# A change to a kernel

A Trainium2 kernel in Tile for eight cores. Each change is traced through the code before it is run; then its result is given, and at the end why.

## The inputs

From the reference program:

~~~python
kernel_name = 'mk_audio_tower_d1_tok_audfeat512_r4_466a31'
~~~

The reference program's inputs, by name, type and shape, before any split over the cores:

~~~text
x: bfloat16 [8, 750, 128]
L0_tok_W1: bfloat16 [128, 512]
L0_tok_b1: bfloat16 [512]
L0_tok_W2: bfloat16 [512, 512]
L0_tok_b2: bfloat16 [512]
L0_tok_W3: bfloat16 [512, 1]
L0_tok_b3: bfloat16 [1]
L0_attn_norm_w: bfloat16 [1, 1, 128]
L0_attn_w_qkv: bfloat16 [128, 1536]
L0_attn_mem_kv: bfloat16 [2, 8, 64, 8]
L0_attn_w_out: bfloat16 [512, 128]
L0_attn_b_out: bfloat16 [128]
L0_attn_out_norm_w: bfloat16 [1, 1, 128]
L0_ffn_switch_w: bfloat16 [16, 128]
L0_ffn_switch_b: bfloat16 [16]
L0_ffn_expert_w: bfloat16 [16, 128, 128]
L0_ffn_expert_b: bfloat16 [16, 128]
~~~

## The kernel

This version passes the check below. Parts that the changes do not touch are left out, as marked.

~~~python
import numpy as np
import ml_dtypes
import concourse.bass as bass
import concourse.tile as tile
from concourse import mybir
from concourse.libnrt import PhysicalAddress, get_dma_mask_from_physical, logical_to_physical_core_id
F32 = mybir.dt.float32
BF16 = mybir.dt.bfloat16
AF = mybir.ActivationFunctionType
OP = mybir.AluOpType
AX = mybir.AxisListType
T, C, H, G, E = 750, 128, 512, 375, 16
NJ, NI, P = 6, 3, 125
CAP = 225.0
LN2 = float(np.log(2.0))
ALL = ("core_a", "core_b", "hbm")
ENG = 8
FOLD = 5
def _to_rank0(arm):
    dst = logical_to_physical_core_id(arm.logical - arm.logical % 8, arm.node_id_4, trn_type="TRN2")
    free = get_dma_mask_from_physical(arm.pa.phys, dst)
    engines = [e for e in range(16) if free >> e & 1][-ENG:]
    assert len(engines) == ENG and dst // 8 == arm.pa.phys // 8
    return PhysicalAddress.from_phys(dst), sum(1 << e for e in engines)
def input_shard_spec():
    return {"x": (ALL, None, None)}
def _consts():
    bf = ml_dtypes.bfloat16
    k = np.arange(128)
    ident = np.eye(128)
    tstrict = (k[:, None] < k[None, :]).astype(np.float64)
    tincl = (k[:, None] <= k[None, :]).astype(np.float64)
    e8t = np.stack([(2 * m + k[:, None] // 64 == np.arange(8)[None, :]) for m in range(4)], axis=1).reshape(128, 32)
    e8 = np.zeros((128, 512))
    e8[0:8] = np.arange(512)[None, :] // 64 == np.arange(8)[:, None]
    ones = np.ones((128, 128))
    rev = np.broadcast_to(np.concatenate([15.0 - np.arange(E), 3.0 - np.arange(E) // 4]), (128, 2 * E))
    tok = FOLD * (k % (P // FOLD)) + k // (P // FOLD)
    tperm = (tok[:, None] < tok[None, :]).astype(np.float64)
    cb = np.concatenate([tstrict, tincl, ones, ones / 128.0, 8.0 * e8t, e8, rev, -ident, tperm], axis=1).astype(bf)
    r = np.arange(8)
    before = (r[None, :, None] < r[:, None, None]) * np.ones((1, 1, 128))
    return ident.astype(bf), cb, before.astype(np.float32).reshape(64, 128)
def kernel(tc, ins, outs):
    nc = tc.nc
    x = ins["x"]
    out = outs[0]
    idn, cbn, befn = _consts()
    id_d = nc.inline_tensor(idn, name="cid")
    cb_d = nc.inline_tensor(cbn, name="cbf")
    bef_d = nc.inline_tensor(befn, name="cbef")
    ET = mybir.EngineType
    order = {ET.PE, ET.Activation, ET.DVE, ET.SP}
    with tc.sbuf_pool(name="const", bufs=1) as cp, tc.sbuf_pool(name="work", bufs=1) as wp, tc.manual_schedule(engines=order):
        def sb(shape, dt, name):
            return wp.tile(shape, dt, name=name)
        nc.scalar.preload_act_table_set("gelu_and_others")
        xs = cp.tile([P, NJ, C], BF16, name="xs")
        nc.sync.dma_start(out=xs[:], in_=x[0].rearrange("(p j) c -> p j c", j=NJ))
        identt = cp.tile([128, 128], BF16, name="identt")
        nc.scalar.dma_start(out=identt[:], in_=id_d[:])
        ident = identt[:]
        w1 = cp.tile([C, H], BF16, name="w1")
        nc.sync.dma_start(out=w1[:], in_=ins["L0_tok_W1"][:])
        b1r = cp.tile([4, 128], BF16, name="b1r")
        nc.scalar.dma_start(out=b1r[:], in_=ins["L0_tok_b1"].rearrange("(a b) -> a b", a=4))
        w2 = cp.tile([128, 4, H], BF16, name="w2")
        w2v = ins["L0_tok_W2"].rearrange("(k p) n -> p k n", p=128)
        nc.sync.dma_start(out=w2[:, 0:2], in_=w2v[:, 0:2])
        smA = cp.tile([8, 128], BF16, name="smA")
        nc.scalar.dma_start(out=smA[0:4], in_=ins["L0_tok_b2"].rearrange("(a b) -> a b", a=4))
        nc.sync.dma_start(out=smA[4:8], in_=ins["L0_tok_W3"].rearrange("(a b) o -> a (b o)", a=4))
        nc.sync.dma_start(out=w2[:, 2:4], in_=w2v[:, 2:4])
        warm = sb([128, 512], BF16, "warm")
        nc.vector.memset(warm[:], 0.0)
        xsh = cp.tile([P, 1, C], BF16, name="xsh")
        nc.vector.memset(xsh[:], 0.0)
        nc.gpsimd.dma_start(out=xsh[0:P - 1], in_=x[0, NJ:].rearrange("(p j) c -> p j c", j=NJ)[:, 0:1])
        cb = cp.tile([128, cbn.shape[1]], BF16, name="cb")
        nc.sync.dma_start(out=cb[:], in_=cb_d[:])
        smB = cp.tile([17, 128], BF16, name="smB")
        nc.gpsimd.dma_start(out=smB[0:1], in_=ins["L0_attn_norm_w"][0])
        nc.gpsimd.dma_start(out=smB[1:17], in_=ins["L0_ffn_switch_w"][:])
        b3 = cp.tile([P, 1], BF16, name="b3")
        nc.gpsimd.dma_start(out=b3[:], in_=ins["L0_tok_b3"].rearrange("(a o) -> a o", a=1).broadcast_to([P, 1]))
        wqkv = cp.tile([C, 1536], BF16, name="wqkv")
        nc.sync.dma_start(out=wqkv[:], in_=ins["L0_attn_w_qkv"][:])
        mem = cp.tile([128, 2, 4, 8], BF16, name="mem")
        nc.gpsimd.dma_start(out=mem[:], in_=ins["L0_attn_mem_kv"].rearrange("t (m h) c n -> (h c) t m n", h=2))
        wout = cp.tile([128, 4, C], BF16, name="wout")
        nc.sync.dma_start(out=wout[:], in_=ins["L0_attn_w_out"].rearrange("(m p) o -> p m o", p=128))
        wob = cp.tile([128, C], BF16, name="wob")
        nc.gpsimd.dma_start(out=wob[:], in_=ins["L0_attn_out_norm_w"][0].broadcast_to([128, C]))
        bout = cp.tile([128, C], BF16, name="bout")
        sbias = cp.tile([128, E], BF16, name="sbias")
        eb = cp.tile([128, C], BF16, name="eb")
        for t in (bout, sbias, eb):
            nc.vector.memset(t[:], 0.0)
        nc.gpsimd.dma_start(out=bout[0:1], in_=ins["L0_attn_b_out"].rearrange("(a o) -> a o", a=1))
        nc.gpsimd.dma_start(out=sbias[0:1], in_=ins["L0_ffn_switch_b"].rearrange("(a o) -> a o", a=1))
        nc.gpsimd.dma_start(out=eb[0:E], in_=ins["L0_ffn_expert_b"][:])
        ew = cp.tile([128, E, C], BF16, name="ew")
        nc.sync.dma_start(out=ew[:], in_=ins["L0_ffn_expert_w"].rearrange("e f d -> f e d"))
        pid = nc.sync.partition_id()
        bef = cp.tile([128, 128], F32, name="bef")
        nc.vector.memset(bef[:], 0.0)
        nc.sync.dma_start(out=bef[0:8], in_=bef_d[bass.ds(pid * 8, 8), :])
        tstr = cb[:, 0:128]
        tinc = cb[:, 128:256]
        ones = cb[:, 256:384]
        ones128 = cb[:, 384:512]
        e8t = cb[:, 512:544].rearrange("p (m h) -> p m h", m=4)
        e8 = cb[:, 544:1056]
        rev2 = cb[0:P, 1056:1088].rearrange("p (a e) -> p a e", a=2)
        rev = cb[0:P, 1056:1072]
        nident = cb[:, 1088:1216]
        tperm = cb[:, 1216:1344]
        ngv = sb([P, G], F32, "ngv")
        nc.gpsimd.iota(ngv[:], pattern=[[-P, NI], [-1, FOLD], [-FOLD, P // FOLD]], base=0, channel_multiplier=0, allow_small_or_imprecise_dtypes=True)
        tstr_f = sb([P, P], F32, "tstr_f")
        ones375_f = sb([P, P], F32, "ones375_f")
        nc.gpsimd.memset(ones375_f[:], 1.0 / 375.0)
        nc.gpsimd.tensor_copy(out=tstr_f[:], in_=tstr[0:P, 0:P])
        hb3 = sb([P, 1], F32, "hb3")
        nc.gpsimd.tensor_scalar(out=hb3[:], in0=b3[:], scalar1=0.5, scalar2=None, op0=OP.mult)
        eps5 = sb([P, 1], F32, "eps5")
        nc.gpsimd.memset(eps5[:], 1e-5)
        onej = sb([P, NJ], F32, "onej")
        nc.gpsimd.memset(onej[:], 1.0)
        xn = sb([128, 384], BF16, "xn")
        nc.gpsimd.memset(xn[:], 0.0)
        mvp = sb([128, 4, 128], BF16, "mvp")
        nc.gpsimd.memset(mvp[:], 0.0)
        nc.gpsimd.tensor_copy(out=mvp[:, :, 119:127], in_=mem[:, 1])
        bd = sb([128, 4, 128], BF16, "bd")
        nc.gpsimd.memset(bd[:], 0.0)
        nqT = sb([128, G], BF16, "nqT")
        nc.gpsimd.memset(nqT[:], 0.0)
        rqA = sb([128, G], BF16, "rqA")
        nc.gpsimd.memset(rqA[:], 0.0)
        rqB = sb([128, G], BF16, "rqB")
        nc.gpsimd.memset(rqB[:], 0.0)
        every = [sb([P // FOLD, 8, FOLD, C], BF16, "every%d" % i) for i in range(NI)]
        ekT = sb([128, 4, 384], BF16, "ekT")
        nc.gpsimd.memset(ekT[:], 0.0)
        bow = sb([128, C], BF16, "bow")
        nc.gpsimd.tensor_tensor(out=bow[:], in0=bout[:], in1=wob[:], op=OP.mult)
        call = sb([128, E], F32, "call")
        nc.gpsimd.memset(call[:], 0.0)
        ohT = sb([128, NI, 128], BF16, "ohT")
        nc.gpsimd.memset(ohT[:], 0.0)
        xT = sb([C, NJ, P], BF16, "xT")
        b1T = sb([128, 4], F32, "b1T")
        b2T = sb([128, 4], F32, "b2T")
        w3T = sb([128, 4], BF16, "w3T")
        swT = sb([128, 16], BF16, "swT")
        nw = sb([128, 1], F32, "nw")
        h1 = sb([128, 4, 2, G], BF16, "h1")
        h2 = sb([128, 4, 2, G], BF16, "h2")
        xneg = sb([P, C], BF16, "xneg")
        xc = sb([P, NJ + 1, C], BF16, "xc")
        xcneg = sb([P, NJ, C], BF16, "xcneg")
        ewT = sb([128, E, C], BF16, "ewT")
        mu = sb([P, NJ], F32, "mu")
        mu7 = sb([P, 1], F32, "mu7")
        wq2 = sb([C, 1536], BF16, "wq2")
        h2v = h2[:].rearrange("h k s q -> h k (s q)")
        th = sb([P, NJ], F32, "th")
        with tc.psum_pool(name="ps1", bufs=1, reuse_waits="tile") as pp:
            wps = pp.tile([128, 2, 512], F32, name="wps", tag="l1", bufs=3)
            def fill(n, w=512):
                for _ in range(n):
                    nc.tensor.matmul(wps[:, 0, 0:w], lhsT=warm[:, 0:128], rhs=warm[:, 0:w], start=True, stop=True)
            fill(5)
            xps = [pp.tile([C, 3, 128], BF16, name="xps%d" % s, tag="sm", bufs=2) for s in range(2)]
            for j in range(NJ):
                nc.tensor.transpose(xps[j // 3][:, j % 3, 0:P], xs[:, j, :], ident[0:P, 0:P])
            nc.vector.tensor_copy(out=xT[:, 0:3], in_=xps[0][:, :, 0:P])
            nc.scalar.copy(out=xT[:, 3:6], in_=xps[1][:, :, 0:P])
            fill(1, 256)
            xTf = xT[:].rearrange("c j p -> c (j p)")
            hps_ = {}
            def l1(m):
                hp = pp.tile([128, 2, 512], F32, name="hp", tag="l1", bufs=3)
                for s in range(2):
                    if m == 0 and s == 1:
                        sps = pp.tile([128, 8], BF16, name="sps", tag="sm", bufs=2)
                        nc.tensor.transpose(sps[:, 0:4], b1r[:], ident[0:4, 0:4])
                        nc.vector.tensor_copy(out=b1T[:], in_=sps[:, 0:4])
                    nc.tensor.matmul(hp[:, s, 0:G], lhsT=w1[:, m * 128:(m + 1) * 128], rhs=xTf[:, s * G:(s + 1) * G], start=True, stop=True)
                nc.scalar.activation(out=h1[:, m], in_=hp[:, :, 0:G], func=AF.Gelu, bias=b1T[:, m:m + 1])
            def l2(m, ks):
                if m not in hps_:
                    hps_[m] = pp.tile([128, 2, 512], F32, name="hq%d" % m, tag="l1", bufs=3)
                for k in ks:
                    for s in range(2):
                        nc.tensor.matmul(hps_[m][:, s, 0:G], lhsT=w2[:, k, m * 128:(m + 1) * 128], rhs=h1[:, k, s], start=(k == 0), stop=(k == 3))
            def g2(m):
                nc.scalar.activation(out=h2[:, m], in_=hps_[m][:, :, 0:G], func=AF.Gelu, bias=b2T[:, m:m + 1])
            l1(0)
            l1(1)
            spt = pp.tile([128, 8], BF16, name="spt", tag="sm", bufs=2)
            nc.tensor.transpose(spt[:], smA[:], ident[0:8, 0:8])
            nc.vector.tensor_copy(out=b2T[:], in_=spt[:, 0:4])
            nc.vector.tensor_copy(out=w3T[:], in_=spt[:, 4:8])
            nc.vector.tensor_reduce(out=mu[:], in_=xs[:], axis=AX.X, op=OP.add)
            nc.vector.tensor_scalar(out=mu[:], in0=mu[:], scalar1=1.0 / C, scalar2=None, op0=OP.mult)
            for j in range(NJ):
                nc.vector.tensor_scalar(out=xc[:, j], in0=xs[:, j], scalar1=mu[:, j:j + 1], scalar2=None, op0=OP.subtract)
            nc.vector.tensor_reduce(out=mu7[:], in_=xsh[:], axis=AX.X, op=OP.add)
            nc.vector.tensor_scalar(out=mu7[:], in0=mu7[:], scalar1=1.0 / C, scalar2=None, op0=OP.mult)
            nc.vector.tensor_scalar(out=xc[:, NJ], in0=xsh[:, 0], scalar1=mu7[:], scalar2=None, op0=OP.subtract)
            nc.vector.tensor_scalar(out=xcneg[:], in0=xc[:, 1:], scalar1=-1.0, scalar2=None, op0=OP.mult)
            nc.vector.tensor_scalar(out=xneg[:], in0=xsh[:, 0], scalar1=-1.0, scalar2=None, op0=OP.mult)
            l1(2)
            l1(3)
            l2(0, [0, 1, 2])
            spb = pp.tile([128, 32], BF16, name="spb", tag="sm", bufs=2)
            l2(1, [0, 1])
            l2(0, [3])
            g2(0)
            l2(1, [2, 3])
            g2(1)
            l2(2, [0, 1, 2, 3])
            g2(2)
            nc.tensor.transpose(spb[:, 0:17], smB[:], ident[0:17, 0:17])
            nc.vector.tensor_copy(out=swT[:], in_=spb[:, 1:17])
            nc.vector.tensor_copy(out=nw[:], in_=spb[:, 0:1])
            nc.vector.tensor_scalar(out=wq2[:], in0=wqkv[:], scalar1=nw[:], scalar2=None, op0=OP.mult)
            l2(3, [0, 1, 2, 3])
            g2(3)
            lp = pp.tile([P, NJ], F32, name="lp", tag="l1", bufs=3)
            def logit(k):
                for j in range(NJ):
                    nc.tensor.matmul(lp[:, j:j + 1], lhsT=h2v[:, k, j * P:(j + 1) * P], rhs=w3T[:, k:k + 1],
                                     start=(k == 0 and j == 0), stop=(k == 3), skip_group_check=True)
            logit(0)
            logit(1)
            logit(2)
            logit(3)
            nc.scalar.activation(out=th[:], in_=lp[:], func=AF.Tanh, bias=hb3[:], scale=0.5)
            nc.scalar.preload_act_table_set("natural_log_exp_and_others")
        pfx = sb([P, NJ], F32, "pfx")
        cs = sb([P, NJ], F32, "cs")
        rt = sb([P, 1], F32, "rt")
        fb = sb([P, NJ, G], BF16, "fb")
        fd = sb([P, NJ, G], BF16, "fd")
        hn = sb([P, NI, C], F32, "hn")
        sq = sb([128, G], BF16, "sq")
# ... lines 250 to 262 left out
        with tc.psum_pool(name="ps2", bufs=1, reuse_waits="tile") as pp:
            def bank(b, shape, dt=F32, name="t"):
                return pp.tile(shape, dt, name=name, tag="b%d" % b)
            def fill2(b, n):
                ft = bank(b, [128, 512], name="ft")
                for _ in range(n):
                    nc.tensor.matmul(ft[:], lhsT=warm[:, 0:128], rhs=warm[:], start=True, stop=True)
            tps8 = [bank(b, [128, 8, C], BF16, name="etp%d" % b) for b in (6, 7)]
            def etr(h):
                for q in range(8):
                    nc.tensor.transpose(tps8[h][:, q], ew[:, h * 8 + q], ident)
            def eev(h):
                nc.vector.tensor_copy(out=ewT[:, h * 8:h * 8 + 8], in_=tps8[h][:])
            fill2(5, 3)
            nc.vector.tensor_tensor_scan(out=pfx[:], data0=onej[:], data1=th[:], initial=0.0, op0=OP.add, op1=OP.add)
            tot = bank(2, [P, 2], name="tot")
            op_ = bank(4, [P, 2], name="op_")
            nc.tensor.matmul(tot[:, 0:1], lhsT=ones375_f[:], rhs=pfx[:, NJ - 1:NJ], start=True, stop=True)
            nc.tensor.matmul(op_[:, 0:1], lhsT=tstr_f[:], rhs=pfx[:, NJ - 1:NJ], start=True, stop=True)
            etr(0)
            fill2(5, 1)
            etr(1)
            nc.vector.reciprocal(out=rt[:], in_=tot[:, 0:1])
            nc.vector.tensor_scalar(out=cs[:], in0=pfx[:], scalar1=op_[:, 0:1], scalar2=rt[:], op0=OP.add, op1=OP.mult)
            hps = bank(3, [128, 512], name="hps")
            ffs = {}
            for j in (0, 2, 4):
                ffs[j] = sb([P, G], BF16, "ff%d" % j)
                nc.scalar.activation(out=ffs[j][:], in_=ngv[:], func=AF.Relu, bias=cs[:, j:j + 1])
            for n, j in enumerate((1, 0, 3, 2, 5, 4)):
                if j % 2:
                    ff = sb([P, G], BF16, "ff%d" % j)
                    nc.vector.tensor_scalar(out=ff[:], in0=ngv[:], scalar1=cs[:, j:j + 1], scalar2=1.0, op0=OP.add, op1=OP.min)
                    nc.vector.tensor_scalar(out=fb[:, j], in0=ff[:], scalar1=0.0, scalar2=None, op0=OP.max)
                else:
                    nc.vector.tensor_scalar(out=fb[:, j], in0=ffs[j][:], scalar1=1.0, scalar2=None, op0=OP.min)
                if j in (0, 2):
                    nc.gpsimd.tensor_tensor(out=fd[:, j + 1], in0=fb[:, j + 1], in1=fb[:, j], op=OP.subtract)
                nc.tensor.matmul(hps[:, 0:G], lhsT=xc[:, j], rhs=fb[:, j], start=(n == 0), stop=False)
                nc.tensor.matmul(hps[:, 0:G], lhsT=xcneg[:, j], rhs=fb[:, j], start=False, stop=(n == NJ - 1))
            hnp = bank(5, [P, 512], name="hnp")
            vps = [bank((4, 6, 7)[i], [128, 128], name="vps%d" % i) for i in range(NI)]
            nc.scalar.copy(out=ewT[:, 0:8], in_=tps8[0][:])
            eev(1)
            for j in (2, 4, 5):
                nc.vector.tensor_tensor(out=fd[:, j], in0=fb[:, j], in1=fb[:, j - 1], op=OP.subtract)
            nats = []
            vt2 = bank(2, [128, 512], name="vt2")
            for m in range(4):
                nc.tensor.matmul(vt2[:, m * 128:(m + 1) * 128], lhsT=mvp[:, m], rhs=ident, start=(m == 0), stop=False, skip_group_check=True)
            for f, j, r in ((fb, 0, xs[:, 0]), (fb, 5, xneg[:]), (fd, 1, xs[:, 1]), (fd, 3, xs[:, 3]), (fd, 2, xs[:, 2]), (fd, 4, xs[:, 4]), (fd, 5, xs[:, 5])):
                for i in range(NI):
                    nats.append((hnp[:, i * 128:(i + 1) * 128], f[:, j, i * P:(i + 1) * P], r))
            def nat(n):
                for _ in range(n):
                    st, sp = len(nats) == 21, len(nats) <= 3
                    o, l, r = nats.pop(0)
                    nc.tensor.matmul(o, lhsT=l, rhs=r, start=st, stop=sp, skip_group_check=True)
            def ln_sq(i):
                c = slice(i * P, (i + 1) * P)
                nc.scalar.activation(out=sq[:, c], in_=hps[:, c], func=AF.Square)
                nc.tensor.matmul(vps[i][:, 0:P], lhsT=ones128, rhs=sq[:, c], start=True, stop=True)
            def ln_ln(i):
                c = slice(i * P, (i + 1) * P)
                nc.scalar.activation(out=lnv[:, c], in_=vps[i][:, 0:P], func=AF.Ln, scale=float(2.0 ** 40))
            def ln_rs(i):
                c = slice(i * P, (i + 1) * P)
                nc.scalar.activation(out=rs[:, c], in_=lnv[:, c], func=AF.Exp, scale=-0.5, bias=20.0 * LN2)
                nc.vector.scalar_tensor_tensor(out=xn[:, c], in0=rs[:, c], scalar=float(np.sqrt(128e29)), in1=hps[:, c], op0=OP.min, op1=OP.mult)
            qts = []
            def qnat(i):
                qt = bank((0, 1, 4)[i], [P, 512], name="qt%d" % i)
                nc.tensor.matmul(qt[:], lhsT=xn[:, i * P:(i + 1) * P], rhs=wq2[:, 0:512], start=True, stop=True)
                qts.append(qt)
            def qmax(i):
                nc.vector.tensor_reduce(out=negq[:, i], in_=qts[i][:].rearrange("p (h d) -> p h d", h=8), axis=AX.X, op=OP.max, negate=True)
            vts = [bank((7, 6)[t], [128, 512], name="vt%d" % t) for t in (0, 1)] + [vt2]
            def vnat(t):
                nc.tensor.matmul(vts[t][:], lhsT=xn[:, t * 128:(t + 1) * 128], rhs=wq2[:, 1024:1536], start=(t < 2), stop=True, skip_group_check=True)
            def vcopy(t):
                nc.scalar.copy(out=vb[:, t], in_=vts[t][:])
            nat(4)
            ln_sq(0)
# ... lines 346 to 355 left out
            ln_rs(2)
            nc.scalar.copy(out=hn[:].rearrange("p i c -> p (i c)"), in_=hnp[:, 0:384])
            qnat(0)
            qnat(1)
# ... lines 360 to 366 left out
            KB = (5, 2, 6, 3)
            kts = {}
            def kmat(m):
                kt = bank(KB[m], [128, 512], name="kt%d" % m)
                nc.tensor.matmul(kt[:, 0:G], lhsT=wq2[:, 512 + m * 128:512 + (m + 1) * 128], rhs=xn[:, 0:G], start=True, stop=True)
                nc.tensor.matmul(kt[:, G:G + 8], lhsT=ident, rhs=mem[:, 0, m], start=True, stop=True)
                kts[m] = kt
            qTs = {}
            def qmat(m):
                qT = bank((1, 4, 0, 7)[m], [128, 512], name="qT%d" % m)
                qTs[m] = qT
                nc.tensor.matmul(qT[:, 0:G], lhsT=wq2[:, m * 128:(m + 1) * 128], rhs=xn[:, 0:G], start=True, stop=True)
            nqp = bank(5, [8, NI, 128], BF16, name="nqp")
            def qsub(m):
                nc.tensor.matmul(qTs[m][:, 0:G], lhsT=e8[:, m * 128:(m + 1) * 128], rhs=nqT[:], start=False, stop=True, skip_group_check=True)
            def nqt(i):
                nc.tensor.transpose(nqp[:, i, 0:P], negq[:, i], ident[0:P, 0:P])
# ... lines 384 to 400 left out
            def kmax(m):
                nc.vector.tensor_reduce(out=negk[:, m:m + 1], in_=kts[m][:, 0:G + 8], axis=AX.X, op=OP.max, negate=True)
            def kexp(m):
                nc.scalar.activation(out=ekT[:, m, 0:G + 8], in_=kts[m][:, 0:G + 8], func=AF.Exp, bias=negk[:, m:m + 1], accum_out=ksum[:, m:m + 1])
            tps = {}
            def ktr(m):
                tps[m] = bank(KB[m], [128, 3, 128], BF16, name="ktp%d" % m)
                for t in range(3):
                    nc.tensor.transpose(tps[m][:, t], ekT[:, m, t * 128:(t + 1) * 128], ident)
            def kev(m):
                nc.vector.tensor_copy(out=ek[:, m], in_=tps[m][:])
# ... lines 412 to 415 left out
            def qexp(m):
                nc.scalar.activation(out=eq[:, m], in_=qTs[m][:, 0:G], func=AF.Exp)
# ... lines 418 to 423 left out
            def qsum(m):
                a = m // 2
                if m % 2:
                    sns[a] = bank((1, 0)[a], [P, NI, 4], name="sn%d" % a)
                for i in range(NI):
                    nc.tensor.matmul(sns[a][:, i], lhsT=eq[:, m, i * P:(i + 1) * P], rhs=e8t[:, m, 4 * a:4 * a + 4],
                                     start=(m % 2 == 1 and i == 0), stop=(m % 2 == 0), skip_group_check=True)
            def qrec(a):
                with nc.allow_low_precision("softmax weights are bf16"):
                    nc.vector.reciprocal(out=rqn[:, :, 4 * a:4 * a + 4], in_=sns[a][:])
            def qrt(a):
                rqp = bank((1, 0)[a], [4, NI, 128], BF16, name="rqp%d" % a)
                for i in range(NI):
                    nc.tensor.transpose(rqp[:, i, 0:P], rqn[:, i, 4 * a:4 * a + 4], ident[0:P, 0:P])
                nc.vector.tensor_copy(out=rqs[a][0:4].rearrange("h (i p) -> h i p", i=NI), in_=rqp[:, :, 0:P])
            rbs = {}
            def rbm(m):
                rb = bank({3: 7, 2: 3, 1: 4, 0: 0}[m], [128, 512], name="rb%d" % m)
                rbs[m] = rb
                nc.tensor.matmul(rb[:, 0:G], lhsT=e8[:, (m % 2) * 128:(m % 2 + 1) * 128], rhs=rqs[m // 2][:], start=True, stop=True)
            def qnm(m):
                nc.vector.tensor_tensor(out=qn[:, m], in0=rbs[m][:, 0:G], in1=eq[:, m], op=OP.mult)
# ... lines 446 to 455 left out
            kev(3)
            fill2(7, 1)
            qrt(1)
            qsum(1)
# ... lines 460 to 465 left out
            ktr(1)
            nc.scalar.copy(out=ek[:, 1], in_=tps[1][:])
            qrt(0)
            rbm(2)
            qnm(2)
            ktr(0)
            nc.scalar.copy(out=ek[:, 0], in_=tps[0][:])
            nc.vector.reciprocal(out=rk[:], in_=ksum[:])
            cts = [None, bank(6, [128, 2, 128], name="ct1")]
            mps = [bank(2, [128, 2, C], name="mp0"), None]
            def ctx(d):
                for m in (2 * d + 1, 2 * d):
                    for t in range(3):
                        nc.tensor.matmul(cts[d][:, m % 2], lhsT=vb[:, t, m * 128:(m + 1) * 128], rhs=ek[:, m, t], start=(t == 0), stop=(t == 2))
# ... lines 480 to 487 left out
            for d in (1, 0):
                nc.scalar.copy(out=bd[0:64, 2 * d:2 * d + 2, 0:64], in_=cts[d][0:64, :, 0:64])
                nc.scalar.copy(out=bd[64:128, 2 * d:2 * d + 2, 64:128], in_=cts[d][64:128, :, 64:128])
            for m in (3, 2, 1, 0):
                nc.tensor.matmul(mps[m // 2][:, m % 2], lhsT=bd[:, m], rhs=wout[:, m], start=True, stop=True)
            for m in (3, 2):
                nc.scalar.activation(out=mm[:, m], in_=mps[1][:, m % 2], func=AF.Copy, scale=rk[:, m:m + 1])
            nc.vector.tensor_tensor(out=mm[:, 0:2], in0=mps[0][:], in1=rk[:, 0:2].unsqueeze(2).broadcast_to([128, 2, C]), op=OP.mult)
            nc.vector.tensor_tensor(out=mmw[:], in0=mm[:], in1=wob[:].unsqueeze(1).broadcast_to([128, 4, C]), op=OP.mult)
            aos = [bank((4, 1, 0)[i], [P, C], name="ao%d" % i) for i in range(NI)]
            aws = [bank((5, 6, 3)[i], [P, C], name="aw%d" % i) for i in range(NI)]
            def attn(outs_, bias, w):
                for i in range(NI):
                    nc.tensor.matmul(outs_[i][:], lhsT=ones[:, 0:P], rhs=bias[:], start=True, stop=False)
                for m in (3, 2, 1, 0):
                    for i in range(NI):
                        nc.tensor.matmul(outs_[i][:], lhsT=qn[:, m, i * P:(i + 1) * P], rhs=w[:, m], start=False, stop=(m == 0))
            attn(aos, bout, mm)
            attn(aws, bow, mmw)
            ss = sb([P, NI], F32, "ss")
            rs2 = sb([P, NI], F32, "rs2")
            sqs = sb([P, NI, C], BF16, "sqs")
            hr = sb([P, NI, C], F32, "hr")
            ao2 = sb([P, C], F32, "ao2")
            xf = sb([P, NI, C], BF16, "xf")
            xfT = sb([128, G], BF16, "xfT")
            st6 = sb([P, NI, 6], F32, "st6")
            mv2 = sb([P, NI, 2], F32, "mv2")
            rstd = sb([P, NI], F32, "rstd")
            xp = [bank((2, 4, 1)[i], [128, 128], BF16, name="xp%d" % i) for i in range(NI)]
            for i in range(2):
                nc.scalar.activation(out=sqs[:, i], in_=aos[i][:], func=AF.Square, accum_out=ss[:, i:i + 1])
            nc.vector.tensor_copy(out=ao2[:], in_=aos[2][:])
            nc.vector.scalar_tensor_tensor(out=sqs[:, 2], in0=ao2[:], scalar=1.0, in1=ao2[:], op0=OP.mult, op1=OP.mult, accum_out=ss[:, 2:3])
            nc.scalar.activation(out=rs2[:], in_=ss[:], func=AF.Ln, scale=float(2.0 ** 40))
            nc.scalar.activation(out=rs2[:], in_=rs2[:], func=AF.Exp, scale=-0.5, bias=20.0 * LN2)
            nc.vector.tensor_scalar(out=rs2[:], in0=rs2[:], scalar1=1e12, scalar2=float(np.sqrt(128.0)), op0=OP.min, op1=OP.mult)
            def res(i):
                nc.vector.scalar_tensor_tensor(out=hr[:, i], in0=aws[i][:], scalar=rs2[:, i:i + 1], in1=hn[:, i], op0=OP.mult, op1=OP.add)
            def stat(i):
                nc.vector.bn_stats(out=st6[:, i], in_=hr[:, i])
            def aggr(i):
                nc.vector.bn_aggr(out=mv2[:, i], in_=st6[:, i])
            def rst(i, n):
                nc.scalar.activation(out=rstd[:, i:i + n], in_=mv2[:, i:i + n, 1], func=AF.Ln, bias=eps5[:])
                nc.scalar.activation(out=rstd[:, i:i + n], in_=rstd[:, i:i + n], func=AF.Exp, scale=-0.5)
            fill2(7, 8)
            lg = [bank(0, [P, 1, E], name="lg0"), bank(7, [P, 2, E], name="lg1")]
            for n, t in enumerate(lg):
                nc.tensor.matmul(t[:], lhsT=ones[:, 0:P], rhs=sbias[:].unsqueeze(1).broadcast_to([128, n + 1, E]), start=True, stop=False, skip_group_check=True)
            res(0)
            res(1)
            stat(0)
# ... lines 541 to 548 left out
            for i in range(NI):
                nc.vector.tensor_scalar(out=xf[:, i], in0=hr[:, i], scalar1=mv2[:, i, 0:1], scalar2=rstd[:, i:i + 1], op0=OP.subtract, op1=OP.mult)
                nc.tensor.transpose(xp[i][:, 0:P], xf[:, i], ident[0:P, 0:P])
            nc.scalar.copy(out=xfT[:, 0:P], in_=xp[0][:, 0:P])
            nc.scalar.copy(out=xfT[:, P:2 * P], in_=xp[1][:, 0:P])
            nc.scalar.copy(out=xfT[:, 2 * P:], in_=xp[2][:, 0:P])
            def logits(i):
                nc.tensor.matmul(lg[i > 0][:, max(i - 1, 0)], lhsT=xfT[:, i * P:(i + 1) * P], rhs=swT[:], start=False, stop=True, skip_group_check=True)
            dd = [bank(b, [P, C], name="dd%d" % i) for i, b in enumerate((6, 3, 4))]
            def minus(i):
                nc.tensor.matmul(dd[i][:], lhsT=nident[0:P, 0:P], rhs=xf[:, i], start=True, stop=False)
            mx = sb([P, NI], F32, "mx")
            pr = sb([P, NI], F32, "pr")
# ... lines 562 to 572 left out
            def lgi(i):
                return lg[i > 0][:, max(i - 1, 0)]
            def rank_(i):
                nc.vector.scalar_tensor_tensor(out=rr[:, i], in0=lgi(i).unsqueeze(1).broadcast_to([P, 2, E]), scalar=mx[:, i:i + 1], in1=rev2, op0=OP.is_ge, op1=OP.mult)
            def group(i):
                nc.tensor.matmul(rbp[i > 0][:, i * P:(i + 1) * P], lhsT=rg[:, i, 1:2].broadcast_to([P, 128]), rhs=ident[0:P, 0:P], start=True, stop=True)
            def mask(g, i, n=1):
                c = slice(i * P, (i + n) * P)
                nc.vector.scalar_tensor_tensor(out=xm[:, g, c], in0=rbp[i > 0][:, c], scalar=float(3 - g), in1=xfT[:, c], op0=OP.is_equal, op1=OP.mult)
            ysb = {(0, 0): 0, (1, 0): 1, (1, 2): 5, (2, 0): 2, (2, 2): 7}
            def expert(i, l0=0, l1_=4, gs=range(4)):
                if (i, l0, l1_) not in ys:
                    y = ys[i, l0, l1_] = bank(ysb[i, l0], [P, l1_ - l0, C], name="ys%d%d" % (i, l0))
                    for l in range(l0, l1_):
                        ys[i, l] = y[:, l - l0]
                for g in gs:
                    nc.tensor.matmul(ys[i, l0, l1_][:].rearrange("p l c -> p (l c)"), lhsT=xm[:, g, i * P:(i + 1) * P],
                                     rhs=ewT[:, 4 * g + l0:4 * g + l1_].rearrange("d e f -> d (e f)"), start=(g == 0), stop=(g == 3))
            logits(0)
            nc.vector.tensor_reduce(out=mx[:, 0:1], in_=lg[0][:], axis=AX.X, op=OP.max)
# ... lines 593 to 596 left out
            minus(2)
            fill2(5, 1)
            rank_(0)
            nc.vector.tensor_reduce(out=mx[:, 1:], in_=lg[1][:], axis=AX.X, op=OP.max)
# ... lines 601 to 636 left out
            def dprod(i, l0, l1_):
                nc.vector.tensor_tensor(out=yp[:, i, l0:l1_], in0=ys[i, l0, l1_][:], in1=om[:, i, l0:l1_].unsqueeze(2).broadcast_to([P, l1_ - l0, C]), op=OP.mult)
            def aprod(i, l0, l1_):
                for l in range(l0, l1_):
                    nc.scalar.activation(out=yp[:, i, l], in_=ys[i, l], func=AF.Copy, scale=om[:, i, l:l + 1])
            base = sb([P, NI, C], F32, "base")
# ... lines 643 to 646 left out
            def total(i):
                for l in range(4):
                    nc.tensor.matmul(dd[i][:], lhsT=ident[0:P, 0:P], rhs=yp[:, i, l], start=False, stop=(l == 3))
            def final(i):
                nc.vector.scalar_tensor_tensor(out=ob[i][:], in0=dd[i][:], scalar=ka[:, i:i + 1], in1=base[:, i], op0=OP.mult, op1=OP.add)
# ... lines 652 to 700 left out
~~~

## The check

Each version is built for the chip and then run in the instruction-level simulator with its race detector on. The run must end, and the outputs must be finite and agree with the reference within bounds. A version can fail by a data race, a semaphore race, a deadlock, NaN or inf, wrong values, a read of memory that it has not written, or a refusal by the build. The simulator fills memory that was never written with NaN and refuses most reads of bytes that still belong to an earlier tile. Tile gives a tile its slot at its first write; tiles of one tag take their slots in the order in which the code first writes them, while other ready work may be reordered; a deadlock over slots is found when the kernel is built.

## Change 1, to the kernel above

~~~diff
--- before.py
+++ after.py
@@ -40,13 +40,12 @@
     cb = np.concatenate([tstrict, tincl, ones, ones / 128.0, 8.0 * e8t, e8, rev, -ident, tperm], axis=1).astype(bf)
     r = np.arange(8)
     before = (r[None, :, None] < r[:, None, None]) * np.ones((1, 1, 128))
-    return ident.astype(bf), cb, before.astype(np.float32).reshape(64, 128)
+    return cb, before.astype(np.float32).reshape(64, 128)
 def kernel(tc, ins, outs):
     nc = tc.nc
     x = ins["x"]
     out = outs[0]
-    idn, cbn, befn = _consts()
-    id_d = nc.inline_tensor(idn, name="cid")
+    cbn, befn = _consts()
     cb_d = nc.inline_tensor(cbn, name="cbf")
     bef_d = nc.inline_tensor(befn, name="cbef")
     ET = mybir.EngineType
@@ -56,23 +55,27 @@
             return wp.tile(shape, dt, name=name)
         nc.scalar.preload_act_table_set("gelu_and_others")
         xs = cp.tile([P, NJ, C], BF16, name="xs")
-        nc.sync.dma_start(out=xs[:], in_=x[0].rearrange("(p j) c -> p j c", j=NJ))
-        identt = cp.tile([128, 128], BF16, name="identt")
-        nc.scalar.dma_start(out=identt[:], in_=id_d[:])
-        ident = identt[:]
+        xv = x[0].rearrange("(p j) c -> p j c", j=NJ)
+        nc.sync.dma_start(out=xs[:, 0:3], in_=xv[:, 0:3])
+        diag = sb([128, 128], F32, "diag")
+        nc.gpsimd.iota(diag[:], pattern=[[-1, 128]], base=0, channel_multiplier=1, allow_small_or_imprecise_dtypes=True)
+        b1r = cp.tile([4, 128], BF16, name="b1r")
+        nc.gpsimd.dma_start(out=b1r[:], in_=ins["L0_tok_b1"].rearrange("(a b) -> a b", a=4))
         w1 = cp.tile([C, H], BF16, name="w1")
-        nc.sync.dma_start(out=w1[:], in_=ins["L0_tok_W1"][:])
-        b1r = cp.tile([4, 128], BF16, name="b1r")
-        nc.scalar.dma_start(out=b1r[:], in_=ins["L0_tok_b1"].rearrange("(a b) -> a b", a=4))
+        nc.scalar.dma_start(out=w1[:], in_=ins["L0_tok_W1"][:])
+        nc.sync.dma_start(out=xs[:, 3:6], in_=xv[:, 3:6])
         w2 = cp.tile([128, 4, H], BF16, name="w2")
         w2v = ins["L0_tok_W2"].rearrange("(k p) n -> p k n", p=128)
         nc.sync.dma_start(out=w2[:, 0:2], in_=w2v[:, 0:2])
+        nc.sync.dma_start(out=w2[:, 2:4], in_=w2v[:, 2:4])
         smA = cp.tile([8, 128], BF16, name="smA")
         nc.scalar.dma_start(out=smA[0:4], in_=ins["L0_tok_b2"].rearrange("(a b) -> a b", a=4))
         nc.sync.dma_start(out=smA[4:8], in_=ins["L0_tok_W3"].rearrange("(a b) o -> a (b o)", a=4))
-        nc.sync.dma_start(out=w2[:, 2:4], in_=w2v[:, 2:4])
         warm = sb([128, 512], BF16, "warm")
         nc.vector.memset(warm[:], 0.0)
+        identt = cp.tile([128, 128], BF16, name="identt")
+        nc.vector.tensor_scalar(out=identt[:], in0=diag[:], scalar1=0.0, scalar2=None, op0=OP.is_equal)
+        ident = identt[:]
         xsh = cp.tile([P, 1, C], BF16, name="xsh")
         nc.vector.memset(xsh[:], 0.0)
         nc.gpsimd.dma_start(out=xsh[0:P - 1], in_=x[0, NJ:].rearrange("(p j) c -> p j c", j=NJ)[:, 0:1])
@@ -165,45 +168,54 @@
         mu7 = sb([P, 1], F32, "mu7")
         wq2 = sb([C, 1536], BF16, "wq2")
         h2v = h2[:].rearrange("h k s q -> h k (s q)")
+        rsum = sb([P, 1], F32, "rsum")
+        six = sb([P, 1], F32, "six")
+        nc.gpsimd.memset(six[:], float(NJ))
         th = sb([P, NJ], F32, "th")
         with tc.psum_pool(name="ps1", bufs=1, reuse_waits="tile") as pp:
-            wps = pp.tile([128, 2, 512], F32, name="wps", tag="l1", bufs=3)
+            def ring(name, shape=[128, 512], dt=F32):
+                return pp.tile(shape, dt, name=name, tag="p", bufs=7)
+            wps = ring("wps")
             def fill(n, w=512):
                 for _ in range(n):
-                    nc.tensor.matmul(wps[:, 0, 0:w], lhsT=warm[:, 0:128], rhs=warm[:, 0:w], start=True, stop=True)
-            fill(5)
-            xps = [pp.tile([C, 3, 128], BF16, name="xps%d" % s, tag="sm", bufs=2) for s in range(2)]
-            for j in range(NJ):
-                nc.tensor.transpose(xps[j // 3][:, j % 3, 0:P], xs[:, j, :], ident[0:P, 0:P])
-            nc.vector.tensor_copy(out=xT[:, 0:3], in_=xps[0][:, :, 0:P])
-            nc.scalar.copy(out=xT[:, 3:6], in_=xps[1][:, :, 0:P])
-            fill(1, 256)
+                    nc.tensor.matmul(wps[:, 0:w], lhsT=warm[:, 0:128], rhs=warm[:, 0:w], start=True, stop=True)
             xTf = xT[:].rearrange("c j p -> c (j p)")
-            hps_ = {}
-            def l1(m):
-                hp = pp.tile([128, 2, 512], F32, name="hp", tag="l1", bufs=3)
-                for s in range(2):
-                    if m == 0 and s == 1:
-                        sps = pp.tile([128, 8], BF16, name="sps", tag="sm", bufs=2)
-                        nc.tensor.transpose(sps[:, 0:4], b1r[:], ident[0:4, 0:4])
-                        nc.vector.tensor_copy(out=b1T[:], in_=sps[:, 0:4])
-                    nc.tensor.matmul(hp[:, s, 0:G], lhsT=w1[:, m * 128:(m + 1) * 128], rhs=xTf[:, s * G:(s + 1) * G], start=True, stop=True)
-                nc.scalar.activation(out=h1[:, m], in_=hp[:, :, 0:G], func=AF.Gelu, bias=b1T[:, m:m + 1])
-            def l2(m, ks):
-                if m not in hps_:
-                    hps_[m] = pp.tile([128, 2, 512], F32, name="hq%d" % m, tag="l1", bufs=3)
-                for k in ks:
-                    for s in range(2):
-                        nc.tensor.matmul(hps_[m][:, s, 0:G], lhsT=w2[:, k, m * 128:(m + 1) * 128], rhs=h1[:, k, s], start=(k == 0), stop=(k == 3))
-            def g2(m):
-                nc.scalar.activation(out=h2[:, m], in_=hps_[m][:, :, 0:G], func=AF.Gelu, bias=b2T[:, m:m + 1])
-            l1(0)
-            l1(1)
-            spt = pp.tile([128, 8], BF16, name="spt", tag="sm", bufs=2)
-            nc.tensor.transpose(spt[:], smA[:], ident[0:8, 0:8])
-            nc.vector.tensor_copy(out=b2T[:], in_=spt[:, 0:4])
-            nc.vector.tensor_copy(out=w3T[:], in_=spt[:, 4:8])
+            def xtr(s):
+                xps = ring("xps%d" % s, [C, 3, 128], BF16)
+                for j in range(3):
+                    nc.tensor.transpose(xps[:, j, 0:P], xs[:, 3 * s + j, :], ident[0:P, 0:P])
+                nc.vector.tensor_copy(out=xT[:, 3 * s:3 * s + 3], in_=xps[:, :, 0:P])
+            def small(src, n, k):
+                t = pp.tile([128, 32], BF16, name="sm%d" % k, tag="sm", bufs=1)
+                nc.tensor.transpose(t[:, 0:n], src[:], ident[0:n, 0:n])
+                return t
+            def l1(m, s):
+                hp = ring("hp%d%d" % (m, s))
+                nc.tensor.matmul(hp[:, 0:G], lhsT=w1[:, m * 128:(m + 1) * 128], rhs=xTf[:, s * G:(s + 1) * G], start=True, stop=True)
+                nc.scalar.activation(out=h1[:, m, s], in_=hp[:, 0:G], func=AF.Gelu, bias=b1T[:, m:m + 1])
+            def l2(m, s):
+                hq = ring("hq%d%d" % (m, s))
+                for k in range(4):
+                    nc.tensor.matmul(hq[:, 0:G], lhsT=w2[:, k, m * 128:(m + 1) * 128], rhs=h1[:, k, s], start=(k == 0), stop=(k == 3))
+                return hq
+            def g2(m, s, hq):
+                nc.scalar.activation(out=h2[:, m, s], in_=hq[:, 0:G], func=AF.Gelu, bias=b2T[:, m:m + 1])
+            fill(4)
+            xtr(0)
+            t = small(b1r, 4, 0)
+            nc.vector.tensor_copy(out=b1T[:], in_=t[:, 0:4])
+            fill(1)
+            l1(0, 0)
+            l1(1, 0)
+            xtr(1)
+            l1(2, 0)
+            l1(3, 0)
+            l1(0, 1)
+            l1(1, 1)
             nc.vector.tensor_reduce(out=mu[:], in_=xs[:], axis=AX.X, op=OP.add)
+            t = small(smA, 8, 1)
+            nc.vector.tensor_copy(out=b2T[:], in_=t[:, 0:4])
+            nc.vector.tensor_copy(out=w3T[:], in_=t[:, 4:8])
             nc.vector.tensor_scalar(out=mu[:], in0=mu[:], scalar1=1.0 / C, scalar2=None, op0=OP.mult)
             for j in range(NJ):
                 nc.vector.tensor_scalar(out=xc[:, j], in0=xs[:, j], scalar1=mu[:, j:j + 1], scalar2=None, op0=OP.subtract)
@@ -212,34 +224,32 @@
             nc.vector.tensor_scalar(out=xc[:, NJ], in0=xsh[:, 0], scalar1=mu7[:], scalar2=None, op0=OP.subtract)
             nc.vector.tensor_scalar(out=xcneg[:], in0=xc[:, 1:], scalar1=-1.0, scalar2=None, op0=OP.mult)
             nc.vector.tensor_scalar(out=xneg[:], in0=xsh[:, 0], scalar1=-1.0, scalar2=None, op0=OP.mult)
-            l1(2)
-            l1(3)
-            l2(0, [0, 1, 2])
-            spb = pp.tile([128, 32], BF16, name="spb", tag="sm", bufs=2)
-            l2(1, [0, 1])
-            l2(0, [3])
-            g2(0)
-            l2(1, [2, 3])
-            g2(1)
-            l2(2, [0, 1, 2, 3])
-            g2(2)
-            nc.tensor.transpose(spb[:, 0:17], smB[:], ident[0:17, 0:17])
-            nc.vector.tensor_copy(out=swT[:], in_=spb[:, 1:17])
-            nc.vector.tensor_copy(out=nw[:], in_=spb[:, 0:1])
+            q = {}
+            q[0, 0] = l2(0, 0)
+            l1(2, 1)
+            l1(3, 1)
+            g2(0, 0, q[0, 0])
+            for m in (1, 2, 3):
+                q[m, 0] = l2(m, 0)
+                g2(m, 0, q[m, 0])
+            q[0, 1] = l2(0, 1)
+            g2(0, 1, q[0, 1])
+            t = small(smB, 17, 2)
+            nc.vector.tensor_copy(out=swT[:], in_=t[:, 1:17])
+            nc.vector.tensor_copy(out=nw[:], in_=t[:, 0:1])
             nc.vector.tensor_scalar(out=wq2[:], in0=wqkv[:], scalar1=nw[:], scalar2=None, op0=OP.mult)
-            l2(3, [0, 1, 2, 3])
-            g2(3)
-            lp = pp.tile([P, NJ], F32, name="lp", tag="l1", bufs=3)
-            def logit(k):
-                for j in range(NJ):
-                    nc.tensor.matmul(lp[:, j:j + 1], lhsT=h2v[:, k, j * P:(j + 1) * P], rhs=w3T[:, k:k + 1],
+            lp = ring("lp")
+            def logit(k, s):
+                for j in range(3 * s, 3 * s + 3):
+                    nc.tensor.matmul(lp[0:P, j:j + 1], lhsT=h2v[:, k, j * P:(j + 1) * P], rhs=w3T[:, k:k + 1],
                                      start=(k == 0 and j == 0), stop=(k == 3), skip_group_check=True)
-            logit(0)
-            logit(1)
-            logit(2)
-            logit(3)
-            nc.scalar.activation(out=th[:], in_=lp[:], func=AF.Tanh, bias=hb3[:], scale=0.5)
-            nc.scalar.preload_act_table_set("natural_log_exp_and_others")
+            for m in (1, 2, 3):
+                q[m, 1] = l2(m, 1)
+                g2(m, 1, q[m, 1])
+            for s in range(2):
+                for k in range(4):
+                    logit(k, s)
+            nc.scalar.activation(out=th[:], in_=lp[0:P, 0:NJ], func=AF.Tanh, bias=hb3[:], scale=0.5, accum_out=rsum[:])
         pfx = sb([P, NJ], F32, "pfx")
         cs = sb([P, NJ], F32, "cs")
         rt = sb([P, 1], F32, "rt")
@@ -267,21 +277,14 @@
                 ft = bank(b, [128, 512], name="ft")
                 for _ in range(n):
                     nc.tensor.matmul(ft[:], lhsT=warm[:, 0:128], rhs=warm[:], start=True, stop=True)
-            tps8 = [bank(b, [128, 8, C], BF16, name="etp%d" % b) for b in (6, 7)]
-            def etr(h):
-                for q in range(8):
-                    nc.tensor.transpose(tps8[h][:, q], ew[:, h * 8 + q], ident)
-            def eev(h):
-                nc.vector.tensor_copy(out=ewT[:, h * 8:h * 8 + 8], in_=tps8[h][:])
-            fill2(5, 3)
-            nc.vector.tensor_tensor_scan(out=pfx[:], data0=onej[:], data1=th[:], initial=0.0, op0=OP.add, op1=OP.add)
             tot = bank(2, [P, 2], name="tot")
             op_ = bank(4, [P, 2], name="op_")
-            nc.tensor.matmul(tot[:, 0:1], lhsT=ones375_f[:], rhs=pfx[:, NJ - 1:NJ], start=True, stop=True)
-            nc.tensor.matmul(op_[:, 0:1], lhsT=tstr_f[:], rhs=pfx[:, NJ - 1:NJ], start=True, stop=True)
-            etr(0)
-            fill2(5, 1)
-            etr(1)
+            for t, w in ((tot, ones375_f), (op_, tstr_f)):
+                nc.tensor.matmul(t[:, 0:1], lhsT=w[:], rhs=six[:], start=True, stop=False)
+            for t, w in ((tot, ones375_f), (op_, tstr_f)):
+                nc.tensor.matmul(t[:, 0:1], lhsT=w[:], rhs=rsum[:], start=False, stop=True)
+            nc.vector.tensor_tensor_scan(out=pfx[:], data0=onej[:], data1=th[:], initial=0.0, op0=OP.add, op1=OP.add)
+            fill2(5, 3)
             nc.vector.reciprocal(out=rt[:], in_=tot[:, 0:1])
             nc.vector.tensor_scalar(out=cs[:], in0=pfx[:], scalar1=op_[:, 0:1], scalar2=rt[:], op0=OP.add, op1=OP.mult)
             hps = bank(3, [128, 512], name="hps")
@@ -298,12 +301,15 @@
                     nc.vector.tensor_scalar(out=fb[:, j], in0=ffs[j][:], scalar1=1.0, scalar2=None, op0=OP.min)
                 if j in (0, 2):
                     nc.gpsimd.tensor_tensor(out=fd[:, j + 1], in0=fb[:, j + 1], in1=fb[:, j], op=OP.subtract)
-                nc.tensor.matmul(hps[:, 0:G], lhsT=xc[:, j], rhs=fb[:, j], start=(n == 0), stop=False)
-                nc.tensor.matmul(hps[:, 0:G], lhsT=xcneg[:, j], rhs=fb[:, j], start=False, stop=(n == NJ - 1))
+                if j != 1:
+                    nc.tensor.matmul(hps[:, 0:G], lhsT=xc[:, j], rhs=fb[:, j], start=(n == 1), stop=False)
+                if j == 5:
+                    nc.tensor.matmul(hps[:, 0:G], lhsT=xc[:, 1], rhs=fd[:, 1], start=False, stop=False)
+                if j != 0:
+                    nc.tensor.matmul(hps[:, 0:G], lhsT=xcneg[:, j], rhs=fb[:, j], start=False, stop=(n == NJ - 1))
+            nc.scalar.preload_act_table_set("natural_log_exp_and_others")
             hnp = bank(5, [P, 512], name="hnp")
             vps = [bank((4, 6, 7)[i], [128, 128], name="vps%d" % i) for i in range(NI)]
-            nc.scalar.copy(out=ewT[:, 0:8], in_=tps8[0][:])
-            eev(1)
             for j in (2, 4, 5):
                 nc.vector.tensor_tensor(out=fd[:, j], in0=fb[:, j], in1=fb[:, j - 1], op=OP.subtract)
             nats = []
@@ -503,7 +509,13 @@
                     for i in range(NI):
                         nc.tensor.matmul(outs_[i][:], lhsT=qn[:, m, i * P:(i + 1) * P], rhs=w[:, m], start=False, stop=(m == 0))
             attn(aos, bout, mm)
+            tps8 = [bank(b, [128, 8, C], BF16, name="etp%d" % b) for b in (7, 2)]
+            def etr(h):
+                for q_ in range(8):
+                    nc.tensor.transpose(tps8[h][:, q_], ew[:, h * 8 + q_], ident)
+            etr(0)
             attn(aws, bow, mmw)
+            etr(1)
             ss = sb([P, NI], F32, "ss")
             rs2 = sb([P, NI], F32, "rs2")
             sqs = sb([P, NI, C], BF16, "sqs")
@@ -514,13 +526,15 @@
             st6 = sb([P, NI, 6], F32, "st6")
             mv2 = sb([P, NI, 2], F32, "mv2")
             rstd = sb([P, NI], F32, "rstd")
-            xp = [bank((2, 4, 1)[i], [128, 128], BF16, name="xp%d" % i) for i in range(NI)]
+            xp = []
             for i in range(2):
                 nc.scalar.activation(out=sqs[:, i], in_=aos[i][:], func=AF.Square, accum_out=ss[:, i:i + 1])
             nc.vector.tensor_copy(out=ao2[:], in_=aos[2][:])
             nc.vector.scalar_tensor_tensor(out=sqs[:, 2], in0=ao2[:], scalar=1.0, in1=ao2[:], op0=OP.mult, op1=OP.mult, accum_out=ss[:, 2:3])
+            nc.vector.tensor_copy(out=ewT[:, 0:8], in_=tps8[0][:])
             nc.scalar.activation(out=rs2[:], in_=ss[:], func=AF.Ln, scale=float(2.0 ** 40))
             nc.scalar.activation(out=rs2[:], in_=rs2[:], func=AF.Exp, scale=-0.5, bias=20.0 * LN2)
+            nc.scalar.copy(out=ewT[:, 8:16], in_=tps8[1][:])
             nc.vector.tensor_scalar(out=rs2[:], in0=rs2[:], scalar1=1e12, scalar2=float(np.sqrt(128.0)), op0=OP.min, op1=OP.mult)
             def res(i):
                 nc.vector.scalar_tensor_tensor(out=hr[:, i], in0=aws[i][:], scalar=rs2[:, i:i + 1], in1=hn[:, i], op0=OP.mult, op1=OP.add)
@@ -531,7 +545,8 @@
             def rst(i, n):
                 nc.scalar.activation(out=rstd[:, i:i + n], in_=mv2[:, i:i + n, 1], func=AF.Ln, bias=eps5[:])
                 nc.scalar.activation(out=rstd[:, i:i + n], in_=rstd[:, i:i + n], func=AF.Exp, scale=-0.5)
-            fill2(7, 8)
+            fill2(7, 5)
+            xp += [bank((2, 4, 1)[i], [128, 128], BF16, name="xp%d" % i) for i in range(NI)]
             lg = [bank(0, [P, 1, E], name="lg0"), bank(7, [P, 2, E], name="lg1")]
             for n, t in enumerate(lg):
                 nc.tensor.matmul(t[:], lhsT=ones[:, 0:P], rhs=sbias[:].unsqueeze(1).broadcast_to([128, n + 1, E]), start=True, stop=False, skip_group_check=True)
~~~

### Trace

1. The diff, in order.
 - `_consts` drops the identity. `identt` is now built from `diag` (GpSimd iota) by `is_equal`.
 - The loads are split and reordered over queues: `xs` in halves, `b1r` on gpsimd, `w1` on scalar.
 - `rsum` and `six` are new [P,1] F32 tiles.
 - Pool `ps1` changes to tag "p" (7 buffers) plus "sm" (1 buffer). Its layer helpers work per half `s`.
 - `th` gains `accum_out=rsum[:]`, and the table preload moves later.
 - In `ps2`, `tot` and `op_` become two-step sums. The `etp` tiles leave banks 6 and 7 and come back later in banks 7 and 2.
 - The `hps` loop gets conditions on `j` and `start=(n == 1)`.
 - `xp` is created later, and `fill2(7, 8)` becomes `fill2(7, 5)`.

2. Identity. `pattern=[[-1, 128]]` with `channel_multiplier=1` gives p - j in F32. Equal to 0.0 gives 1.0 only on the diagonal. The values are small integers and the output is BF16 in SBUF. `sb` is defined above `diag`. The first reader is `xtr(0)`, after the vector write in the code, so Tile has the edge. Closed.

3. Loads. `xs[:, 0:3]` and `xs[:, 3:6]` cover all six slices of NJ=6. `w1`, `b1r`, `smA[0:4]`, `smA[4:8]` and both halves of `w2` still have writers. Nothing is left unwritten here.

4. PSUM space in `ps1`. A [128,512] F32 tile is 2048 bytes, one bank. Seven buffers of "p" plus one of "sm" make 8 banks, exactly the limit. `xps` is 3*128*2 = 768 bytes and fits one bank.

5. Could the ring deadlock under the manual order? First writes run: wps 0, xps0 1, hp00 2, hp10 3, xps1 4, hp20 5, hp30 6, hp01 7, hp11 8, hq00 9, hp21 10, hp31 11, hq10 12, hq20 13, hq30 14, hq01 15, hq11 16, hq21 17, hq31 18, lp 19.
 - First reuse: hp01 takes wps's slot, whose last writer was `fill(1)`, earlier on PE.
 - Middle: hq00 takes hp00's slot, released by the first Gelu. hp31 takes xps1's slot, released by the vector copy before `mu`.
 - Last: hq11 takes hp21's slot, released by the `l1(2, 1)` Gelu, which precedes hq11 on ScalarE's list. lp takes hq10's slot, released by `g2(1, 0, ...)`.
 - ScalarE's order is eight l1 Gelus, then the g2 calls. `l1(2, 1)` and `l1(3, 1)` stand on PE after `l2(0, 0)`, which needs only the s=0 Gelus.
 Every wait points backwards, so no cycle forms.

6. Tag "sm". The `smA` transpose waits for the `b1T` copy. The `smB` transpose waits for the `w3T` copy. Both copies precede the next vector consumer in the code, and neither depends on a later PE instruction.

7. Logits. `start=(k == 0 and j == 0)` is true only at `logit(0, 0)`, which is issued first into lp's bank. Columns 3 to 5 at k=0 find their bits clear and overwrite. `lp[0:P, 0:NJ]` is fully written before Tanh reads it.

8. `rsum` and `six`. The scan gives pfx[5] = 6 + sum(th). The new matmuls add weight*6 and weight*rsum, the same product. `tot` is in bank 2 and `op_` in bank 4, so the two open groups do not clear each other's bits. The start flags come first in each group. Closed.

9. Table preload. Only Relu runs between Tanh and the moved preload. The Trainium skill's ScalarE page says that cheap functions such as relu are in every set.

10. The `hps` loop. Is the algebra kept? `xcneg[j]` is -xc[j+1]. Dropping xc[1]*fb[1] and xcneg[0]*fb[0] leaves xc[1]*(fb[1]-fb[0]) = xc[1]*fd[1] to add, and the j == 5 line adds it. `fd[:, 1]` is written at j=0 on GpSimd, before j=5. The sum is right on paper.

11. Is the start flag on the first matmul? The loop is `enumerate((1, 0, 3, 2, 5, 4))`.
 - n=0, j=1: `if j != 1` is false and `if j == 5` is false. `if j != 0` is true, so xcneg[1]*fb[1] is issued with `start=False, stop=False`. It is the first write of `hps`, bank 3.
 - n=1, j=0: `if j != 1` is true, so xc[0]*fb[0] is issued with `start=(n == 1)`, which is true. `if j != 0` is false.
 - n=2, j=3: both matmuls are issued with start false.
 - n=4, j=5: xc[5], xc[1]*fd[1], then xcneg[5].
 - n=5, j=4: the last xcneg has stop true.
 So the group's first matmul has no start, and the second one has it. PE is in `order`, so its instructions keep the code order.

12. What does the n=0 matmul meet? Bank 3 was used in `ps1`, which filled all 8 banks. If it held a ring tile, that tile's matmuls wrote columns 0 to 374 and set their bits. The PSUM page of the Trainium skill states that a matmul without `first_mm` accumulates wherever the bit is set. The matmul therefore adds to bytes of an earlier tile: a read-modify-write of data that `hps` never wrote. The simulator follows the written-bits and refuses reads of an earlier tile's bytes. The call also lacks `skip_group_check=True`, so a group check may speak at the same instruction.

13. If nothing refuses it, the n=1 start clears the bank's bits and overwrites columns 0:375. The term -xc[2]*fb[1] is then lost from `hps`, and every output after the normalisation is finite but wrong. Either way this version cannot give the right result.

14. Remaining places. `etp7` in bank 7 and `etp2` in bank 2 are read into `ewT` halves 0:8 and 8:16, by VectorE and ScalarE, before `fill2(7, 5)` and `xp[0]` reuse those banks. Bank 2's earlier `mp0` is read by the `mm[:, 0:2]` product ahead of that. `xp` is filled by `+=` before its first use. `vps` in banks 6 and 7 lost only the wait on the old `etp` tiles. Some neighbouring lines are left out, but no fault shows.

15. Weighing. The misplaced start in the `hps` loop is certain on every schedule. It is met first as an accumulation onto an earlier tile's bytes at n=0, ahead of the lost term that would give wrong values. The forecast is a refused read of stale PSUM data, with wrong values as the next most likely result.

Verdict before the run: it reads memory that it has not written, or goes out of bounds (chance of passing: 3 in 100).

### Result

The version read memory that it had not written, or went out of bounds.

~~~text
concourse.bass_interp.WorkerFailure: Worker process crashed during simulation: 1 (exit code 1), 2 (exit code 1), 3 (exit code 1), 4 (exit code 1), 5 (exit code 1), 6 (exit code 1), 7 (exit code 1), 8 (exit code 1)
Worker 1 raised RuntimeError: Attempt to read data for psum tensor hps_390 (id: 27) accessed memory that's potentially conflicting with
- hq20_286 (line 177, id: 16)
(The other workers' errors are in this exception's `raised`, and on stderr.)
~~~

## Trying a fix

Steps 11 and 12 found this fault. The reader, `hps_390` (id 27), is the unflagged n=0 accumulation. `hq20_286` (line 177, id 16) is the `ps1` ring tile still recorded on its bytes. The start belongs on that `xcneg` matmul, and only there.

~~~diff
--- before.py
+++ after.py
@@ -303,9 +303,9 @@
                     nc.gpsimd.tensor_tensor(out=fd[:, j + 1], in0=fb[:, j + 1], in1=fb[:, j], op=OP.subtract)
                 if j != 1:
-                    nc.tensor.matmul(hps[:, 0:G], lhsT=xc[:, j], rhs=fb[:, j], start=(n == 1), stop=False)
+                    nc.tensor.matmul(hps[:, 0:G], lhsT=xc[:, j], rhs=fb[:, j], start=False, stop=False)
                 if j == 5:
                     nc.tensor.matmul(hps[:, 0:G], lhsT=xc[:, 1], rhs=fd[:, 1], start=False, stop=False)
                 if j != 0:
-                    nc.tensor.matmul(hps[:, 0:G], lhsT=xcneg[:, j], rhs=fb[:, j], start=False, stop=(n == NJ - 1))
+                    nc.tensor.matmul(hps[:, 0:G], lhsT=xcneg[:, j], rhs=fb[:, j], start=(n == 0), stop=(n == NJ - 1))
             nc.scalar.preload_act_table_set("natural_log_exp_and_others")
             hnp = bank(5, [P, 512], name="hnp")
~~~

At n=0 only the `xcneg` matmul is issued, so it now overwrites columns 0 to 374, and the nine other matmuls add to it. The last `xcneg`, at n=5, still stops the group. No tile, bank or dependency is added. The remaining risk is a second fault hidden behind the crash, in the moved `etp` tiles or beside left-out lines. The printed order of banks 7 and 2 shows none, so a pass is likely. Chance of passing: 90 in 100.

The patched version passed the check.

The pass confirms that moving the start from the n=1 `xc` matmul to the n=0 `xcneg` matmul cures the fault; the patched version was not run on a chip. It adds no order and gives up no part of the change. "the nine other matmuls add to it" is false: ten follow, five with `xc[:, j]`, one with `fd[:, 1]` and four with `xcneg`. Both edits were run together, so neither is proven alone. No other printed place shows the slip.

## Why change 1 failed

The rule is on the PSUM page of the Trainium skill: the first matmul of an accumulation group must carry `first_mm`, unless the written-bits under it are already clear or the data there is zero, because one without it accumulates wherever a written-bit is set.

In the kernel before change 1, the `xc` matmul ran at j=1 with `start=(n == 0)`, so the group began properly.

A chip would be harmed too (not run): by the same page the late start clears the bank's bits and overwrites the product of n=0, so -xc[2]*fb[1] is lost with no error.

The trace in hindsight. The forecast was right. Step 11 decided it by running the first trips of the loop, and step 12 followed it to a read of an earlier tile's bytes.

Recounted: the ring order of step 5 puts hq20 13th after wps, in hp30's slot, with no later tenant, which fits the tile that the message names.

Two clauses outside what the verdict rests on need correction. Step 12 says that any ring tile's matmuls wrote columns 0 to 374; lp, also a last tenant of its slot, wrote only columns 0 to 5. Step 5 puts hq11 on ScalarE's list; hq11 is written on PE, and what holds is that the `l1(2, 1)` Gelu stands before its first matmul in the code.

The result settles step 12's conditional "If it held a ring tile": it did. On the missing `skip_group_check=True`, the message shown is the refused read and no group check; the patched version lacks the flag on these calls too. Step 13's lost term was never seen in a run, since the crash came first; the patched version does not lose it. Step 9 leaned on left-out lines between Tanh and the preload, and step 14 on those around banks 6 and 7; the patched version keeps both.

To carry over. When a change puts conditions on the matmuls of an accumulation group, list the matmuls in issue order and check that the start flag falls on the first one really issued, especially where the bank last held another pool's matmul output.
